# A change to a kernel

A Trainium2 kernel in raw Bass. Each change is traced through the code before it is run; then its result is given, and at the end why.

## The inputs

From the reference program:

~~~python
kernel_name = 'mk_xattn_ffn_d2_seqx_r8_ea6d0d'
~~~

The reference program's inputs, by name, type and shape:

~~~text
x: float32 [128, 64, 128]
ctx_1024: float32 [128, 64, 128]
L0_xattn_wq: float32 [128, 128]
L0_xattn_wk: float32 [128, 128]
L0_xattn_wv: float32 [128, 128]
L0_xattn_wo: float32 [128, 128]
L0_xattn_rel_bias: float32 [32, 16]
L0_ffn_gate_w: float32 [15, 128]
L0_ffn_fc1_w: float32 [15, 256, 128]
L0_ffn_fc1_b: float32 [15, 256]
L0_ffn_geglu_mult: float32 [15, 128]
L0_ffn_fc2_w: float32 [15, 128, 128]
L0_ffn_fc2_b: float32 [15, 128]
L0_ffn_s_fc1_w: float32 [512, 128]
L0_ffn_s_fc1_b: float32 [512]
L0_ffn_s_geglu_mult: float32 [256]
L0_ffn_s_fc2_w: float32 [128, 256]
L0_ffn_s_fc2_b: float32 [128]
L1_xattn_wq: float32 [16, 128, 8]
L1_xattn_bq: float32 [16, 8]
L1_xattn_wk: float32 [16, 128, 8]
L1_xattn_bk: float32 [16, 8]
L1_xattn_wv: float32 [16, 128, 8]
L1_xattn_bv: float32 [16, 8]
L1_xattn_wo: float32 [128, 128]
L1_xattn_bo: float32 [128]
L1_ffn_gate_w: float32 [16, 128]
L1_ffn_w_gate_up: float32 [16, 128, 128]
L1_ffn_w_down: float32 [16, 64, 128]
L1_ffn_shared_w_gate: float32 [352, 128]
L1_ffn_shared_w_up: float32 [352, 128]
L1_ffn_shared_w_down: float32 [128, 352]
L1_ffn_shared_gate_w: float32 [1, 128]
~~~

## The kernel

This version passes the check below. Parts that the changes do not touch are left out, as marked.

~~~python
import math
from contextlib import ExitStack
import numpy as np
import concourse.bass as bass
from concourse import mybir
ALU = mybir.AluOpType
ACT = mybir.ActivationFunctionType
AX = mybir.AxisListType
F32 = mybir.dt.float32
F32R = mybir.dt.float32r
U32 = mybir.dt.uint32
P = 128
B, S, D = 128, 64, 128
H, DH = 16, 8
HQ, HJ = 4, 4
NC = 4
TOK = B * S
TILES = TOK // P
HP = H // 2
AT = 2
AN = AT * P
AG = TILES // AT
FT = 4
FN = FT * P
FG = TILES // FT
NE = 16
ROWS = 64
EPS = 1e-5
NB = (17, 11)
NCOMB = (15, 11)
TOPK = (3, 2)
LOGITS = (15, 17)
EXPERTS = (15, 16)
NBUCKET = 32
def add(k, n):
    return k + n if n else k
def at_least(engine, sem, value):
    if isinstance(value, int) and value <= 0:
        return
    engine.wait_ge(sem, value)
def stand_alone(engine, mem):
    engine.sem_inc(mem.tick, 1)
class Turn:
    def __init__(self, k, u):
        self.k, self.u = k, u
    def __add__(self, n):
        v = self.u + n
        return Turn(add(self.k, v // 2), v % 2)
    def times(self, per, extra=0):
        return add(self.k * (2 * per), per * self.u + extra)
    def loads(self, per):
        return add(self.k * (16 * per), 16 * per)
def run_groups(engine, groups, emit, start=0):
    emit(Turn(start, 0), True, False)
    emit(Turn(start, 1), False, False)
    with engine.Fori(start + 1, start + groups // 2 - 1) as k:
        emit(Turn(k, 0), False, False)
        emit(Turn(k, 1), False, False)
    k = start + groups // 2 - 1
    emit(Turn(k, 0), False, False)
    emit(Turn(k, 1), False, True)
class Memory:
    def __init__(self, nc, ctx):
        def sb(name, shape, dt=F32):
            return ctx.enter_context(nc.sbuf_tensor(name, shape, dt))
        self.ident = sb("ident", [P, P])
        self.iota = sb("iota", [P, NE])
        self.minus_half = sb("minus_half", [P, FT])
        self.bias = sb("bias", [P, H * S])
        self.rel = sb("rel", [NBUCKET, H])
        self.buckets = sb("buckets", [NBUCKET, 2 * S - 1])
        self.stage = sb("stage", [P, max(NB) * P])
        self.wq, self.wk, self.wv, self.wo = (sb(n, [P, D]) for n in ("wq", "wk", "wv", "wo"))
        self.bqk = sb("bqk", [P, 2])
        self.bv, self.bo = sb("bv", [P, D]), sb("bo", [P, D])
        self.x = sb("x", [P, 2, AT, D])
# ... lines 77 to 83 left out
        self.rstd = sb("rstd", [P, FT])
        self.xcT = sb("xcT", [P, 2 * AN])
        self.qk = sb("qk", [P, 2, 2 * AN], F32R)
        self.kstage = sb("kstage", [P, HJ, AN], F32R)
        self.qst = sb("qst", [P, 2, HJ * AT, 2, P], F32R)
        self.kst = sb("kst", [P, 2, HQ, HJ, AN], F32R)
        self.vst = sb("vst", [P, 2, 2 * AT * HP, 32])
        self.probs = sb("probs", [P, 2, H * S])
        self.rowmax = sb("rowmax", [P, 2, H])
        self.probsT = sb("probsT", [P, 2, 4 * P])
        self.o_sb = sb("o_sb", [P, 2 * AN])
        self.rden = sb("rden", [P, AT * HP, 2])
        self.onorm = sb("onorm", [P, AN])
        self.oT = sb("oT", [P, AN])
        nb = max(NB)
        self.wg = [sb(f"wg{i}", [P, nb, P], F32R) for i in range(2)]
        self.wu = [sb(f"wu{i}", [P, nb, P], F32R) for i in range(2)]
        self.wd = [sb(f"wd{i}", [P, nb, P], F32R) for i in range(2)]
        self.b2 = [sb(f"b2{i}", [ROWS, D], F32R) for i in range(2)]
        self.stack = self.wd[1][:, 0:4 * HJ, :].rearrange("p (i c j) m -> p i c j m", i=2, c=2)
        self.sel = sb("sel", [ROWS, max(NCOMB), P], F32R)
        self.bgu = sb("bgu", [P, 2, nb])
        self.mult = sb("mult", [P, nb])
        self.gateT = sb("gateT", [P, max(LOGITS)])
        def ps(name, banks):
            return ctx.enter_context(nc.psum_tensor(name, [P, banks * 512], F32))
        self.banks = [ps(f"bank{i}", n) for i, n in enumerate((2, 2, 1, 1, 1, 1))]
def constants(nc, mem, dram, sem):
    loaded, bias_summed, bias_ready, zeroed, values_set = (
        sem[n] for n in ("const_loaded", "bias_summed", "bias_ready", "zeroed", "values_set"))
    BIAS_FIRST = 40
    def sync(sp):
        sp.dma_start(mem.rel[:], dram["rel_bias"]).then_inc(loaded, 16)
        sp.dma_start(mem.buckets[:], dram["buckets"]).then_inc(loaded, 16)
        sp.dma_start(mem.ident[:], dram["ident"]).then_inc(loaded, 16)
        sp.dma_start(mem.iota[:], dram["iota"]).then_inc(loaded, 16)
    def tensor(pe, part):
        pe.wait_ge(loaded, 64)
        keys = range(BIAS_FIRST) if part == 0 else range(BIAS_FIRST, S)
        for s in keys:
            for b in range(2):
                last = nc.tensor.matmul(mem.banks[0][b * S:(b + 1) * S, s * H:(s + 1) * H],
                                        mem.buckets[:, S - 1 - s:2 * S - 1 - s], mem.rel[:], start=True, stop=True)
        last.then_inc(bias_summed, 1)
    def scalar(act):
        act.wait_ge(bias_summed, 2)
        nc.scalar.copy(mem.bias[:].rearrange("p (h s) -> p h s", h=H),
                       mem.banks[0][:, :].rearrange("p (s h) -> p h s", h=H)).then_inc(bias_ready, 1)
    def gpsimd(pool):
        nc.gpsimd.memset(mem.minus_half[:], -0.5).then_inc(zeroed, 1)
        nc.gpsimd.memset(mem.kst[:].bitcast(F32), 0.0).then_inc(zeroed, 1)
        nc.gpsimd.memset(mem.qst[:].bitcast(F32), 0.0).then_inc(zeroed, 1)
        pool.wait_ge(zeroed, 1)
    def vector(dve):
        nc.vector.memset(mem.vst[:], 0.0).then_inc(values_set, 1)
        dve.wait_ge(values_set, 1)
        for h2 in range(2):
            nc.vector.memset(mem.vst[h2 * S:(h2 + 1) * S, :, :, 16 + 8 * h2:24 + 8 * h2], 1.0)\
                .then_inc(values_set, 1)
        dve.wait_ge(values_set, 3)
    return dict(sync=sync, tensor=tensor, scalar=scalar, gpsimd=gpsimd, vector=vector)
def attention(nc, sem, once, mem, dram, layer, x_dram, out_dram, x_ready, beside):
    BASE = layer * (AG // 2)
# ... lines 147 to 152 left out
    tr_done, xcT_ready = sem("tr_done"), sem("xcT_ready")
    qk_done, qk_hi, qk_lo = sem("qk_done"), sem("qk_hi"), sem("qk_lo")
    v_done, v_ready = sem("v_done"), sem("v_ready")
    scores_done, scores_read, max_ready, shifted = sem("scores_done"), sem("scores_read"), sem("max_ready"), sem("shifted")
# ... lines 157 to 159 left out
    y_done, res_biased, added = sem("y_done"), sem("res_biased"), sem("added")
    scores, pT_ps, o_ps, tp_v, qk_ps, tail = mem.banks
    WEIGHTS = (5, 5 + 8)[layer]
    xt = x_dram.rearrange("(g t p) d -> p g t d", t=AT, p=P)
    ct = dram["ctx"].rearrange("(g t p) d -> p g t d", t=AT, p=P)
    ot = out_dram.rearrange("(g t p) d -> p g t d", t=AT, p=P)
    def group_of(ap, turn):
        g = turn.times(1, -layer * AG)
        if isinstance(g, int):
            return ap[:, g, :, :]
        return ap[:, bass.ds(g, 1), :, :].rearrange("p a t d -> p (a t) d")
    def exists(turn):
        return not isinstance(turn.k, int) or 0 <= turn.times(1, -2 * BASE) < AG
# ... lines 173 to 187 left out
    def opening(turn):
        return layer == 0 and isinstance(turn.k, int) and turn.times(1) == 0
    def sync(sp, part):
        def load_x(h):
            at_least(sp, xn_ready, h.times(1, -1))
            stand_alone(sp, mem)
            sp.dma_start(mem.x[:, h.u], group_of(xt, h)).then_inc(x_loaded[h.u], 16)
        def load_ctx(h):
            at_least(sp, tr_done, h.times(1, -1))
            stand_alone(sp, mem)
            sp.dma_start(mem.ctx[:, h.u], group_of(ct, h)).then_inc(ctx_loaded[h.u], 16)
        def load_res(h):
            at_least(sp, added, h.times(1, -1))
            stand_alone(sp, mem)
            sp.dma_start(mem.xres[:, h.u], group_of(xt, h)).then_inc(res_loaded[h.u], 16)
        def spread_keys(h):
            if opening(h):
                sp.wait_ge(once["zeroed"], 2)
            at_least(sp, k_staged, h.times(2, 2))
            stand_alone(sp, mem)
            at_least(sp, scores_done, h.times(2 * AT, -2 * AT))
            stand_alone(sp, mem)
            for h4 in range(HQ):
                rows = slice(32 * h4, 32 * h4 + 32)
                sp.dma_start(mem.kst[rows, h.u, h4, :, :].bitcast(F32), mem.kstage[rows, :, :].bitcast(F32))\
                    .then_inc(k_spread[h.u], 16)
        def store(h):
            at_least(sp, added, h.times(1, 1))
            stand_alone(sp, mem)
            sp.dma_start(group_of(ot, h), mem.xnew[:, h.u]).then_inc(stored[h.u], 16)
        def load_weights():
            for n, t in (("wq", mem.wq), ("wk", mem.wk), ("wv", mem.wv), ("wo", mem.wo)):
                sp.dma_start(t[:], dram[f"{n}{layer}"]).then_inc(w_loaded, 16)
            if layer:
                sp.dma_start(mem.bqk[:], dram["bqk"]).then_inc(w_loaded, 16)
                sp.dma_start(mem.bv[:], dram["bv"].to_broadcast([P, D])).then_inc(w_loaded, 16)
                sp.dma_start(mem.bo[:], dram["bo"].to_broadcast([P, D])).then_inc(w_loaded, 16)
            sp.dma_start(mem.stage[:, 0:4 * HJ * P], dram["stack"]).then_inc(w_loaded, 16)
        if part == 0 and layer:
            for s, v in x_ready["first"]:
# ... lines 228 to 231 left out
        if part == 0:
            load_weights()
        def step(g):
            if exists(g + 3):
                load_x(g + 3)
                load_ctx(g + 3)
            if exists(g + 1):
                spread_keys(g + 1)
            if exists(g + -2):
                store(g + -2)
            if exists(g):
                load_res(g)
        run_steps(sp, step, "sync", part)
    def tensor(pe, part):
        def transposes(h):
            at_least(pe, xn_ready, h.times(1, 1))
            at_least(pe, ctx_loaded[h.u], h.loads(1))
            at_least(pe, v_ready, h.times(1))
            for t in range(AT):
                nc.tensor.transpose(tp_v[:, t * P:(t + 1) * P], mem.xn[:, h.u, t, :], mem.ident[:])
            for t in range(AT):
                last = nc.tensor.transpose(tp_v[:, AN + t * P:AN + (t + 1) * P], mem.ctx[:, h.u, t, :], mem.ident[:])
            last.then_inc(tr_done, 1)
        def project_qk(h):
            at_least(pe, xcT_ready, h.times(1, 1))
            at_least(pe, q_placed, h.times(2))
            nc.tensor.matmul(qk_ps[:, 0:AN], mem.wq[:], mem.xcT[:, 0:AN], start=True, stop=True)
            nc.tensor.matmul(qk_ps[:, AN:2 * AN], mem.wk[:], mem.xcT[:, AN:2 * AN], start=True, stop=True)\
                .then_inc(qk_done, 1)
        def stack(h, n):
            if n == 0:
                at_least(pe, qk_hi, h.times(1, 1))
                at_least(pe, qk_lo, h.times(1, 1))
            elif n < 3:
                at_least(pe, k_staged, h.times(2, n))
            else:
                at_least(pe, q_placed, h.times(2, 1))
            i = 1 - n // 2
            for jj in range(2):
                out = qk_ps[:, jj * AN:(jj + 1) * AN]
                for part in range(2):
                    last = nc.tensor.matmul(out, mem.stack[:, i, part, 2 * (n % 2) + jj, :],
                                            mem.qk[:, part, i * AN:(i + 1) * AN], start=(part == 0), stop=(part == 1))
            last.then_inc(stacked, 1)
        def project_v(h):
            at_least(pe, xcT_ready, h.times(1, 1))
            for b in range(2 * AT):
                for h2 in range(2):
                    last = nc.tensor.matmul(tp_v[h2 * S:(h2 + 1) * S, b * 64:(b + 1) * 64],
                                            mem.xcT[:, AN + b * S:AN + (b + 1) * S],
                                            mem.wv[:, h2 * 64:(h2 + 1) * 64], start=True, stop=True)
            last.then_inc(v_done, 1)
        def score(g, t):
            if opening(g):
                pe.wait_ge(once["bias_ready"], 1)
            at_least(pe, q_placed, g.times(2, 2))
            at_least(pe, k_spread[g.u], g.loads(HQ))
            for half in range(2):
                at_least(pe, shifted if layer else scores_read, g.times(2 * AT, 2 * t - 1 + half - layer * AG))
                for j in range(half * HJ // 2, (half + 1) * HJ // 2):
                    for b in range(2):
                        last = nc.tensor.matmul(scores[:, j * 256:(j + 1) * 256], mem.qst[:, g.u, j * AT + t, b, :],
                                                mem.kst[:, g.u, :, j, t * P + b * S:t * P + (b + 1) * S],
                                                start=(b == 0), stop=(b == 1))
                last.then_inc(scores_done, 1)
        def transpose_probs(g, t):
            at_least(pe, exp_done, g.times(AT, t + 1))
            for half in range(2):
                at_least(pe, pT_ready, g.times(2 * AT, 2 * t - 1 + half))
                for i in range(4):
                    hp = 4 * half + i
                    last = nc.tensor.transpose(pT_ps[:, hp * P:(hp + 1) * P],
                                               mem.probs[:, t, hp * P:(hp + 1) * P], mem.ident[:])
                last.then_inc(pT_done, 1)
# ... lines 306 to 318 left out
        def back_o(g):
            at_least(pe, o_ready, g.times(1, 1))
            at_least(pe, added, g.times(1))
            for i in range(2 * AT):
                last = nc.tensor.transpose(tail[:, i * P:(i + 1) * P], mem.o_sb[:, i * P:(i + 1) * P], mem.ident[:])
            last.then_inc(oT_back, 1)
        def transpose_o(g):
            at_least(pe, normed, g.times(1, 1))
            for t in range(AT):
                last = nc.tensor.transpose(tail[:, t * P:(t + 1) * P], mem.onorm[:, t * P:(t + 1) * P], mem.ident[:])
            last.then_inc(oT_done, 1)
        def project_o(g):
            at_least(pe, oT_ready, g.times(1, 1))
            for t in range(AT):
                last = nc.tensor.matmul(tail[:, AN + t * P:AN + (t + 1) * P], mem.oT[:, t * P:(t + 1) * P],
                                        mem.wo[:], start=True, stop=True)
            last.then_inc(y_done, 1)
        if part:
            pe.wait_ge(w_loaded, 16 * WEIGHTS)
            pe.wait_ge(stack_ready, layer + 1)
            if layer:
                pe.wait_ge(w_scaled, 2)
        def step(g):
            if exists(g + 1):
                project_qk(g + 1)
            if exists(g):
                score(g, 0)
            if exists(g + -2):
                transpose_o(g + -2)
            if exists(g + -1):
                transpose_probs(g + -1, 1)
            if exists(g + -2):
                project_o(g + -2)
            if exists(g + 1):
                stack(g + 1, 0)
                project_v(g + 1)
                stack(g + 1, 1)
            if exists(g + -1):
                values(g + -1, 1)
            if exists(g + 1):
                stack(g + 1, 2)
            if exists(g):
                score(g, 1)
            if exists(g + 1):
                stack(g + 1, 3)
            if exists(g):
                transpose_probs(g, 0)
            if exists(g + 2):
                transposes(g + 2)
            if exists(g + -1):
                back_o(g + -1)
            if exists(g):
                values(g, 0)
        run_steps(pe, step, "tensor", part)
    def scalar(act, part):
        def copy_xcT(h):
            at_least(act, tr_done, h.times(1, 1))
            at_least(act, v_done, h.times(1))
            nc.scalar.copy(mem.xcT[:], tp_v[:]).then_inc(xcT_ready, 1)
        def split_high(h):
            at_least(act, qk_done, h.times(1, 1))
            at_least(act, stacked, h.times(4))
            if layer:
                nc.scalar.activation(mem.qk[:, 0, 0:AN], qk_ps[:, 0:AN], ACT.Identity, bias=mem.bqk[:, 0:1])
                nc.scalar.activation(mem.qk[:, 0, AN:2 * AN], qk_ps[:, AN:2 * AN], ACT.Identity,
                                     bias=mem.bqk[:, 1:2]).then_inc(qk_hi, 1)
            else:
                nc.scalar.copy(mem.qk[:, 0, :], qk_ps[:]).then_inc(qk_hi, 1)
        def stage_keys(h, n):
            at_least(act, stacked, h.times(4, n + 1))
            p = h + -1
            if n == 0 and not (isinstance(p.k, int) and p.k < 0):
                at_least(act, k_spread[p.u], p.loads(HQ))
            nc.scalar.copy(mem.kstage[:, 2 * n:2 * n + 2, :].rearrange("p j t -> p (j t)"), qk_ps[:]).then_inc(k_staged, 1)
        def exponentials(g, t):
            if layer:
                at_least(act, shifted, g.times(2 * AT, 2 * t + 2 - AG))
            else:
                at_least(act, shifted, g.times(2 * AT - 1, 2 * t + 1))
                if t == 0:
                    at_least(act, shifted_beside, g.times(1, 1))
            nc.scalar.activation(mem.probs[:, t, :], mem.probs[:, t, :], ACT.Exp).then_inc(exp_done, 1)
        def copy_pT(g, t):
            at_least(act, pv_done, g.times(AT, t))
            for half in range(2):
                at_least(act, pT_done, g.times(2 * AT, 2 * t + half + 1))
                nc.scalar.copy(mem.probsT[:, half, :], pT_ps[:, half * 512:(half + 1) * 512]).then_inc(pT_ready, 1)
        def copy_o(g):
            at_least(act, pv_done, g.times(AT, AT))
            at_least(act, oT_back, g.times(1))
            nc.scalar.copy(mem.o_sb[:], o_ps[:]).then_inc(o_ready, 1)
        def copy_oT(g):
            at_least(act, oT_done, g.times(1, 1))
            at_least(act, y_done, g.times(1))
            nc.scalar.copy(mem.oT[:], tail[:, 0:AN]).then_inc(oT_ready, 1)
        if part:
            act.wait_ge(w_loaded, 16 * WEIGHTS)
            nc.scalar.copy(mem.stack.rearrange("p i c j m -> p (i c j m)"), mem.stage[:, 0:4 * HJ * P])\
                .then_inc(stack_ready, 1)
        def place_queries(h, n):
            if opening(h):
                act.wait_ge(once["zeroed"], 3)
            at_least(act, stacked, h.times(4, 3 + n))
            at_least(act, scores_done, h.times(2 * AT, -2 * AT))
            src = qk_ps[:].rearrange("p (m b s) -> p m b s", b=2, s=S)
            for b in range(2):
                last = nc.scalar.copy(mem.qst[:, h.u, 2 * AT * n:2 * AT * (n + 1), b, b * S:(b + 1) * S],
                                      src[:, :, b, :])
            last.then_inc(q_placed, 1)
        def step(g):
            if exists(g + 1):
                split_high(g + 1)
            if exists(g + -2):
                copy_oT(g + -2)
            if exists(g + -1):
                copy_pT(g + -1, 1)
            if exists(g + 1):
                stage_keys(g + 1, 0)
                stage_keys(g + 1, 1)
            if exists(g):
                exponentials(g, 0)
            if exists(g + 1):
                place_queries(g + 1, 0)
            if exists(g + -1):
                copy_o(g + -1)
            if exists(g + 1):
                place_queries(g + 1, 1)
            if exists(g):
                copy_pT(g, 0)
            if exists(g + 2):
                copy_xcT(g + 2)
            if exists(g):
                exponentials(g, 1)
        run_steps(act, step, "scalar", part)
    def vector(dve, part):
        def layer_norm_stats(h):
            at_least(dve, x_loaded[h.u], h.loads(1))
            at_least(dve, xn_ready, h.times(1))
            for t in range(AT):
                last = nc.vector.bn_stats(mem.st[:, t, :], mem.x[:, h.u, t, :])
            last.then_inc(ln_chain, 1)
            dve.wait_ge(ln_chain, h.times(1, 1))
            stand_alone(dve, mem)
            for t in range(AT):
                last = nc.vector.bn_aggr(mem.mv[:, t, :], mem.st[:, t, :])
            last.then_inc(stats, 1)
        def split_low(h):
            at_least(dve, qk_hi, h.times(1, 1))
            hi = mem.qk[:, 0, :].bitcast(F32)
            if layer:
                for i in range(2):
                    part = slice(i * AN, (i + 1) * AN)
                    last = nc.vector.scalar_tensor_tensor(mem.qk[:, 1, part], qk_ps[:, part], mem.bqk[:, i:i + 1],
                                                          hi[:, part], ALU.add, ALU.subtract)
            else:
                last = nc.vector.tensor_tensor(mem.qk[:, 1, :], qk_ps[:], hi, ALU.subtract)
            last.then_inc(qk_lo, 1)
        def halves(tile, half):
            return tile.rearrange("p (k h s) -> p k h s", k=2, s=S)[:, half]
        def add_bias(g, t, half):
            if opening(g):
                dve.wait_ge(once["bias_ready"], 1)
            at_least(dve, scores_done, g.times(2 * AT, 2 * t + half + 1))
            at_least(dve, pT_done, g.times(2 * AT, 2 * t - 2))
            cols = slice(half * 512, (half + 1) * 512)
            nc.vector.tensor_tensor(mem.probs[:, t, cols], scores[:, cols], mem.bias[:, cols], ALU.add)\
                .then_inc(scores_read, 1)
        def row_max(g, t, half):
            n = g.times(2 * AT, 2 * t + half + 1)
            if layer:
                at_least(dve, scores_done, n)
                at_least(dve, pT_done, g.times(2 * AT, 2 * t - 2))
                raw = halves(scores[:, :], half)
            else:
                dve.wait_ge(scores_read, n)
                raw = halves(mem.probs[:, t, :], half)
            nc.vector.tensor_reduce(mem.rowmax[:, t, half * H // 2:(half + 1) * H // 2], raw, AX.X, ALU.max)\
                .then_inc(max_ready, 1)
        def shift(g, t, half):
            dve.wait_ge(max_ready, g.times(2 * AT, 2 * t + half + 1))
            top = mem.rowmax[:, t, half * H // 2:(half + 1) * H // 2]
            raw = halves(scores[:, :] if layer else mem.probs[:, t, :], half)
            nc.vector.tensor_tensor(halves(mem.probs[:, t, :], half), raw, top.unsqueeze(2).to_broadcast([P, H // 2, S]),
                                    ALU.subtract).then_inc(shifted if layer else shifted_beside, 1)
        def place_values(h):
            at_least(dve, v_done, h.times(1, 1))
            at_least(dve, pv_done, h.times(AT, -AT))
            for h2 in range(2):
                part = slice(h2 * S, (h2 + 1) * S)
                src = tp_v[part, 0:AN].rearrange("p (b n d) -> p b n d", b=2 * AT, n=HP)
                to = mem.vst[part, h.u, :, h2 * DH:(h2 + 1) * DH].rearrange("p (b n) d -> p b n d", b=2 * AT)
                if layer:
                    bias = mem.bv[part, h2 * 64:(h2 + 1) * 64].rearrange("p (n d) -> p n d", n=HP)
                    last = nc.vector.tensor_tensor(to, src, bias.unsqueeze(1).to_broadcast([S, 2 * AT, HP, DH]), ALU.add)
                else:
                    last = nc.vector.tensor_copy(to, src)
            last.then_inc(v_ready, 1)
        def divide(g):
            at_least(dve, oT_back, g.times(1, 1))
            back = tail[:, :].rearrange("p (n k h d) -> p n k h d", n=AT * HP, k=2, h=2)
            nc.vector.reciprocal(mem.rden[:], back[:, :, 1, :, 0]).then_inc(rden_ready, 1)
            dve.wait_ge(rden_ready, g.times(1, 1))
            at_least(dve, oT_done, g.times(1))
            nc.vector.tensor_tensor(mem.onorm[:].rearrange("p (n h d) -> p n h d", n=AT * HP, h=2),
                                    back[:, :, 0, :, :], mem.rden[:].unsqueeze(3).to_broadcast([P, AT * HP, 2, DH]),
                                    ALU.mult).then_inc(normed, 1)
        def add_residual(g):
            at_least(dve, y_done, g.times(1, 1))
            if layer:
                at_least(dve, res_biased, g.times(1, 1 - AG))
            else:
                at_least(dve, res_loaded[g.u], g.loads(1))
            p = g + -2
            if not (isinstance(p.k, int) and p.k < 0):
                at_least(dve, stored[p.u], p.loads(1))
            nc.vector.tensor_tensor(mem.xnew[:, g.u].rearrange("p t d -> p (t d)"), tail[:, AN:2 * AN],
                                    mem.xres[:, g.u].rearrange("p t d -> p (t d)"), ALU.add).then_inc(added, 1)
        if layer and part == 0:
            dve.wait_ge(w_loaded, 16 * WEIGHTS)
            nc.vector.tensor_scalar(mem.wq[:], mem.wq[:], float(DH) ** -0.5, None, ALU.mult).then_inc(w_scaled, 1)
            nc.vector.tensor_scalar(mem.bqk[:, 0:1], mem.bqk[:, 0:1], float(DH) ** -0.5, None, ALU.mult)\
                .then_inc(w_scaled, 1)
            dve.wait_ge(w_scaled, 2)
        def soften(g, t):
            for half in range(2):
                if not layer:
                    add_bias(g, t, half)
            for half in range(2):
                row_max(g, t, half)
            for half in range(2):
                if layer or (t, half) == (0, 1):
                    shift(g, t, half)
# ... lines 551 to 566 left out
    def gpsimd(pool, part):
        def ln_scales(h):
            at_least(pool, stats, h.times(1, 1))
            at_least(pool, xn_ready, h.times(1))
            stand_alone(pool, mem)
            nc.gpsimd.tensor_scalar(mem.veps[:, 0:AT], mem.mv[:, 0:AT, 1], EPS, None, ALU.add).then_inc(pool_chain, 1)
            pool.wait_ge(pool_chain, h.times(1, 1))
            nc.gpsimd.tensor_tensor(mem.rstd[:, 0:AT], mem.veps[:, 0:AT], mem.minus_half[:, 0:AT], ALU.pow)\
                .then_inc(ln_scale, 1)
        def normalise(h):
            at_least(pool, ln_scale, h.times(1, 1))
            stand_alone(pool, mem)
            at_least(pool, tr_done, h.times(1, -1))
            stand_alone(pool, mem)
            for t in range(AT):
                last = nc.gpsimd.tensor_scalar(mem.xn[:, h.u, t, :], mem.x[:, h.u, t, :], mem.mv[:, t, 0:1],
                                               mem.rstd[:, t:t + 1], ALU.subtract, ALU.mult)
            last.then_inc(xn_ready, 1)
        def shift(g, t, half):
            at_least(pool, max_ready, g.times(2 * AT, 2 * t + half + 1))
            part = mem.probs[:, t, half * 512:(half + 1) * 512].rearrange("p (h s) -> p h s", s=S)
            top = mem.rowmax[:, t, half * H // 2:(half + 1) * H // 2]
            nc.gpsimd.tensor_tensor(part, part, top.unsqueeze(2).to_broadcast([P, H // 2, S]), ALU.subtract)\
                .then_inc(shifted, 1)
        def bias_residual(g):
            at_least(pool, res_loaded[g.u], g.loads(1))
            nc.gpsimd.tensor_tensor(mem.xres[:, g.u], mem.xres[:, g.u],
                                    mem.bo[:].unsqueeze(1).to_broadcast([P, AT, D]), ALU.add).then_inc(res_biased, 1)
        pool_chain = gp_chain
        if layer and part == 0:
            pool.wait_ge(w_loaded, 16 * WEIGHTS)
        def step(g):
            if exists(g + 2):
                ln_scales(g + 2)
                normalise(g + 2)
            if exists(g + -1) and layer:
                bias_residual(g + -1)
            if exists(g) and not layer:
                shift(g, 0, 0)
                shift(g, 1, 0)
                shift(g, 1, 1)
# ... lines 608 to 613 left out
def feed_forward(nc, ctx, mem, dram, layer, x_dram, out_dram, x_ready, beside):
    L = f"f{layer}_"
    def sem(name):
        return ctx.enter_context(nc.semaphore(L + name))
    def sb(name, shape, dt=F32):
        return mem_ff(name, shape, dt)
    def mem_ff(name, shape, dt):
        if name not in mem.ff:
            mem.ff[name] = mem.ctx_stack.enter_context(nc.sbuf_tensor("ff_" + name, shape, dt))
        return mem.ff[name]
    nb, ncomb, topk, nlog, nexp = NB[layer], NCOMB[layer], TOPK[layer], LOGITS[layer], EXPERTS[layer]
    act_fn = ACT.Silu if layer else ACT.Gelu
    biased = layer == 0
    w_staged, w_hi, w_lo, w_misc, w_mult, stage_scaled = (sem(n) for n in ("w_staged", "w_hi", "w_lo", "w_misc", "w_mult", "stage_scaled"))
# ... lines 628 to 639 left out
    def xT_of(h):
        return mem.xcT if isinstance(h.k, int) and h.times(1) == 0 else mem.o_sb
    def router_bank(h):
        return y1 if isinstance(h.k, int) and h.times(1) == 0 else tail
    xTh = sb("xTh", [P, 2, FN], F32R)
    xTl = sb("xTl", [P, 2, FN], F32R)
# ... lines 646 to 671 left out
    def group_of(ap, turn):
        g = turn.times(1)
        if isinstance(g, int):
            return ap[:, g, :, :]
        return ap[:, bass.ds(g, 1), :, :].rearrange("p a t d -> p (a t) d")
    def has_comb(b):
        return b < ncomb
    def two_ahead(g):
        return not (isinstance(g.k, int) and 2 * g.k + g.u + 2 >= FG)
    def slots(engine, per_slot):
        def step(g, first, last):
            for b in range(nb):
                per_slot(g, b, first, last)
        run_groups(engine, FG, step)
    def before(g, b, n):
        return (g, b - n) if b >= n else (g + -1, b - n + nb)
    def count(g, b, extra=0):
        return g.times(nb, b + extra)
    LAG = 3
    def buffer_free(engine, g, b):
        at_least(engine, down_done, count(g, b, 1 - (LAG if b >= nb % LAG else nb % LAG)))
    last_turn = Turn(FG // 2 - 1, 1)
    z = Turn(0, 0)
    SLOT_X, SLOT_LOGITS, SLOT_SHIFT, SLOT_EXP, SLOT_Y, SLOT_WEIGHTS, SLOT_COMB = 0, 1, 2, 3, 6, 5, min(nb - 1, 12)
    SLOT_STATS, SLOT_NORMALISE = ((3, 8), (12, 14))[nb > 12]
    ROUTE = ["largest", "shift", "sum_and_top", "inverse_and_places", "scale", "sum_of_top", "guard", "inverse_of_top",
# ... lines 698 to 701 left out
    STEPS = len(ROUTE) - 1
    SHIFTED = ROUTE.index("shift") + 1
    def sync(sp, at=None):
        def load(h):
            at_least(sp, xn_ready, h.times(1, -1))
            stand_alone(sp, mem)
            sp.dma_start(x[:, h.u], group_of(xt, h)).then_inc(x_loaded[h.u], 16)
        def load_res(h):
            at_least(sp, added, h.times(1, -1))
            stand_alone(sp, mem)
            sp.dma_start(xres[:, h.u], group_of(xt, h)).then_inc(res_loaded[h.u], 16)
        def store(h):
            at_least(sp, added, h.times(1, 1))
            stand_alone(sp, mem)
            sp.dma_start(group_of(ot, h), xnew[:, h.u]).then_inc(stored[h.u], 16)
        def load_weights(i):
# ... lines 718 to 726 left out
            if i < 3:
                sp.dma_start(mem.stage[:, 0:nb * P], dram[f"{('wg', 'wu', 'wd')[i]}{layer}"]).then_inc(w_staged, 16)
            else:
                if biased:
                    sp.dma_start(mem.stage[0:ROWS, 0:D], dram["b2"]).then_inc(w_staged, 16)
# ... lines 732 to 743 left out
        def step(g, first, last):
            if last:
                beside("sync", sp)
            if two_ahead(g):
                load(g + 2)
            load_res(g)
            if not first:
                store(g + -1)
        run_groups(sp, FG, step)
        store(last_turn)
    def tensor(pe, at=None):
        def three(out, w, cols, hi, lo, start, stop):
            nc.tensor.matmul(out, w[0][:, cols, :], hi, start=start, stop=False)
            nc.tensor.matmul(out, w[0][:, cols, :], lo, start=False, stop=False)
            return nc.tensor.matmul(out, w[1][:, cols, :], hi, start=False, stop=stop)
        def gate_up(g, b):
            if b == 0:
                at_least(pe, x_hi, g.times(1, 1))
                at_least(pe, x_lo, g.times(1, 1))
            n = b % 2 if nb % 2 == 0 else (b + g.u) % 2
            at_least(pe, act_done, count(g, b, -1))
            three(gate_ps[n], mem.wg, b, xTh[:, g.u], xTl[:, g.u], True, True).then_inc(gate_done, 1)
            at_least(pe, hidden, count(g, b, -1))
            three(up_ps[n], mem.wu, b, xTh[:, g.u], xTl[:, g.u], True, True).then_inc(up_done, 1)
        def router_weights(g, b):
            if b == 0:
                at_least(pe, combT_ready, g.times(1, 1))
            at_least(pe, hidden, count(g, b))
            nc.tensor.matmul(comb_ps[:, :], mem.sel[:, b, :], combT[:, g.u], start=True, stop=True)\
                .then_inc(comb_done, 1)
        def down(g, b):
            n = b % LAG
            at_least(pe, h_hi, count(g, b, 1))
            at_least(pe, h_lo, count(g, b, 1))
            if b == 0:
                at_least(pe, y_ready, g.times(1, -1))
                if biased:
                    nc.tensor.matmul(y_ps[g.u][:, :], mem.b2[0][:], combT[:, g.u], start=True, stop=False)
                    nc.tensor.matmul(y_ps[g.u][:, :], mem.b2[1][:], combT[:, g.u], start=False, stop=False)
            three(y_ps[g.u][:, :], mem.wd, b, hh[n], hl[n], b == 0 and not biased, b == nb - 1)\
                .then_inc(down_done, 1)
        def back_y(g):
            at_least(pe, y_ready, g.times(1, 1))
            at_least(pe, route, g.times(STEPS, 2 * STEPS + SHIFTED))
            for t in range(FT):
                last = nc.tensor.transpose(tail[:, t * P:(t + 1) * P], yT[:, t * P:(t + 1) * P], mem.ident[:])
            last.then_inc(y_back, 1)
        def back_last_but_one(g):
            at_least(pe, y_ready, g.times(1, 1))
            for t in range(FT):
                last = nc.tensor.transpose(tail[:, t * P:(t + 1) * P], yT[:, t * P:(t + 1) * P], mem.ident[:])
            last.then_inc(y_back, 1)
        def transpose_x(h):
            bank = router_bank(h)
            at_least(pe, xn_ready, h.times(1, 1))
            at_least(pe, combT_ready, h.times(1))
            for t in range(FT):
                last = nc.tensor.transpose(bank[:, t * P:(t + 1) * P], xn[:, t, :], mem.ident[:])
            last.then_inc(xT_done, 1)
        def logits(h):
            bank = router_bank(h)
            at_least(pe, xT_ready, h.times(1, 1))
            for t in range(FT):
                last = nc.tensor.matmul(bank[:, t * 32:t * 32 + nlog], xT_of(h)[:, t * P:(t + 1) * P],
                                        mem.gateT[:, 0:nlog], start=True, stop=True)
            last.then_inc(logits_done, 1)
        def transpose_comb(h):
            at_least(pe, added, h.times(1, -1))
            at_least(pe, comb_ready, h.times(1, 1))
            stand_alone(pe, mem)
            bank = router_bank(h)
            for t in range(FT):
                last = nc.tensor.transpose(bank[0:ROWS, t * P:(t + 1) * P], comb2[:, t, :], mem.ident[:])
            last.then_inc(combT_done, 1)
        if at is not None:
            if at == AG - 1:
                transpose_x(z)
            if at == AG:
                pe.wait_ge(w_misc, 16 * (3 if biased else 1))
                logits(z)
            return
# ... lines 825 to 854 left out
    def scalar(act, at=None):
        def activate(g, b):
            n = (b + g.u) % 2
            at_least(act, gate_done, count(g, b, 1))
            at_least(act, hidden, count(g, b, -1))
            if biased:
                nc.scalar.activation(activated[:, n], gate_ps[n], act_fn, bias=mem.bgu[:, 0, b:b + 1])\
                    .then_inc(act_done, 1)
            else:
                nc.scalar.activation(activated[:, n], gate_ps[n], act_fn).then_inc(act_done, 1)
        def high(g, b):
            n = (b + g.u) % 2
            at_least(act, hidden, count(g, b, 1))
            buffer_free(act, g, b)
            nc.scalar.copy(hh[b % LAG], hid[:, n]).then_inc(h_hi, 1)
        def copy_y(g):
            at_least(act, down_done, g.times(nb, nb))
            at_least(act, y_back, g.times(1))
            nc.scalar.copy(yT, y_ps[g.u][:, :]).then_inc(y_ready, 1)
        def copy_xT(h):
            at_least(act, xT_done, h.times(1, 1))
            at_least(act, logits_done, h.times(1))
            at_least(act, x_lo, h.times(1))
            nc.scalar.copy(xT_of(h)[:], router_bank(h)[:, :]).then_inc(xT_ready, 1)
        def high_x(h):
            act.wait_ge(xT_ready, h.times(1, 1))
            at_least(act, up_done, h.times(nb, -nb))
            nc.scalar.copy(xTh[:, h.u], xT_of(h)[:]).then_inc(x_hi, 1)
        def route_exponentials(h):
            at_least(act, route, h.times(STEPS, SHIFTED))
            nc.scalar.activation(pexp[:, :, 0:nexp], z17[:, :, 0:nexp], ACT.Exp).then_inc(route_exp, 1)
        def shared_gate(h):
            at_least(act, route, h.times(STEPS, SHIFTED))
            nc.scalar.activation(comb[:, :, NE:NE + 1], z17[:, :, NE:NE + 1], ACT.Tanh, scale=0.5)\
                .then_inc(route_gate, 1)
        def copy_combT(h):
            at_least(act, combT_done, h.times(1, 1))
            at_least(act, down_done, h.times(nb, 1 - 2 * nb))
            at_least(act, comb_done, h.times(ncomb, -ncomb))
            nc.scalar.copy(combT[:, h.u], router_bank(h)[0:ROWS, :]).then_inc(combT_ready, 1)
        def high_weights(i):
            act.wait_ge(w_staged, 16 * (i + 1 + (i == 3 and biased)))
            if i == 2 and biased:
                act.wait_ge(stage_scaled, 1)
            if i < 3:
                w = (mem.wg, mem.wu, mem.wd)[i]
                nc.scalar.copy(w[0][:, 0:nb, :].rearrange("p b f -> p (b f)"), mem.stage[:, 0:nb * P]).then_inc(w_hi, 1)
                return
            if biased:
                nc.scalar.copy(mem.b2[0][:], mem.stage[0:ROWS, 0:D])
            nc.scalar.copy(mem.sel[:, 0:ncomb, :].rearrange("r b f -> r (b f)"), mem.stage[0:ROWS, D:D + ncomb * P])\
                .then_inc(w_hi, 1)
# ... lines 907 to 939 left out
    def vector(dve, at=None):
# ... lines 941 to 953 left out
        def normalise(h):
            at_least(dve, ln_scale, h.times(1, 1))
            at_least(dve, xT_done, h.times(1))
            for t in range(FT):
                last = nc.vector.tensor_scalar(xn[:, t, :], x[:, h.u, t, :], mem.mv[:, t, 0:1],
                                               mem.rstd[:, t:t + 1], ALU.subtract, ALU.mult)
            last.then_inc(xn_ready, 1)
        def route_step(h, n):
            name = ROUTE[n]
            def rows(column, width):
                return column.to_broadcast([P, FT, width])
# ... lines 965 to 1024 left out
        def multiply(g, b, last):
# ... lines 1026 to 1029 left out
            if has_comb(b):
                if biased:
                    nc.vector.scalar_tensor_tensor(product[n], up_ps[n], mem.bgu[:, 1, b:b + 1], activated[:, n],
                                                   ALU.add, ALU.mult).then_inc(hidden_scaled, 1)
                else:
                    nc.vector.tensor_tensor(product[n], up_ps[n], activated[:, n], ALU.mult)\
# ... lines 1036 to 1041 left out
            else:
                nc.vector.scalar_tensor_tensor(hid[:, n], up_ps[n], mem.bgu[:, 1, b:b + 1], activated[:, n],
                                               ALU.add, ALU.mult).then_inc(hidden, 1)
        def router_steps(g, b, place):
            if b == SLOT_SHIFT:
                route_step(g + 1, place)
            n = 2 * (b - SLOT_WEIGHTS) + place
            if 0 <= n < len(ROUTE) - SHIFTED:
                route_step(g + 1, SHIFTED + n)
        def add_residual(g):
            at_least(dve, y_back, g.times(1, 1))
            at_least(dve, res_loaded[g.u], g.loads(1))
            p = g + -2
            if not (isinstance(p.k, int) and p.k < 0):
                at_least(dve, stored[p.u], p.loads(1))
            nc.vector.tensor_tensor(xnew[:, g.u].rearrange("p t d -> p (t d)"), tail[:, :],
                                    xres[:, g.u].rearrange("p t d -> p (t d)"), ALU.add).then_inc(added, 1)
        def constant_columns():
            nc.vector.memset(comb[:], 0.0).then_inc(w_mult, 1)
            nc.vector.memset(pexp[:], -1.0).then_inc(w_mult, 1)
            dve.wait_ge(w_mult, 2)
            if layer == 0:
                nc.vector.memset(comb[:, :, NE - 1:NE], 1.0).then_inc(w_mult, 1)
                dve.wait_ge(w_mult, 3)
# ... lines 1066 to 1113 left out
    def gpsimd(pool, at=None):
        def ln_scales(h):
            at_least(pool, stats, h.times(1, 1))
            at_least(pool, xn_ready, h.times(1))
            stand_alone(pool, mem)
            nc.gpsimd.tensor_scalar(mem.veps[:], mem.mv[:, :, 1], EPS, None, ALU.add).then_inc(pool_chain, 1)
            pool.wait_ge(pool_chain, h.times(1, 1))
            nc.gpsimd.tensor_tensor(mem.rstd[:], mem.veps[:], mem.minus_half[:], ALU.pow).then_inc(ln_scale, 1)
        def low_x(h):
            at_least(pool, x_hi, h.times(1, 1))
            nc.gpsimd.tensor_tensor(xTl[:, h.u], xT_of(h)[:], xTh.bitcast(F32)[:, h.u], ALU.subtract).then_inc(x_lo, 1)
        def low(g, b):
            n = (b + g.u) % 2
            at_least(pool, h_hi, count(g, b, 1))
            buffer_free(pool, g, b)
            nc.gpsimd.tensor_tensor(hl[b % LAG], hid[:, n], hh[b % LAG].bitcast(F32), ALU.subtract).then_inc(h_lo, 1)
        if at is not None:
            if at == AG - 3:
# ... lines 1132 to 1137 left out
        def slot(g, b, first, last):
            low(g, b)
            if not last:
                if b == SLOT_X + 1:
                    low_x(g + 1)
            if b == SLOT_STATS and two_ahead(g):
                ln_scales(g + 2)
            if last and b == nb - 2:
                beside("gpsimd", pool)
# ... lines 1147 to 1149 left out
def decoder_kernel(nc, dram, out):
    with ExitStack() as ctx:
        mem = Memory(nc, ctx)
        mem.ff, mem.ctx_stack = {}, ctx
        mem.tick = ctx.enter_context(nc.semaphore("tick"))
        once = {n: ctx.enter_context(nc.semaphore(n))
# ... lines 1156 to 1159 left out
        def shared(name):
            if name not in named:
                named[name] = ctx.enter_context(nc.semaphore("attn_" + name))
            return named[name]
        def beside_first(name, engine, n):
            if n == -2 and name == "tensor":
                setup[name](engine, 1)
            if n == -1 and name == "scalar":
                setup[name](engine)
            if n >= AG - 4:
                f0[name](engine, n)
        def beside_second(name, engine, n):
            if n >= AG - 4:
                f1[name](engine, n)
        def before_second(name, engine):
            a1[name](engine, 0)
# ... lines 1176 to 1180 left out
        def phases(engine, name):
            if name == "tensor":
                setup[name](engine, 0)
            elif name != "scalar":
                setup[name](engine)
            a0[name](engine, 0)
            a0[name](engine, 1)
            f0[name](engine)
            a1[name](engine, 1)
            f1[name](engine)
        @block.sync
        def _(sp):
            phases(sp, "sync")
            for s, v in out_ready["all"]:
                sp.wait_ge(s, v)
        @block.tensor
        def _(pe):
            phases(pe, "tensor")
        @block.scalar
        def _(act):
            phases(act, "scalar")
        @block.vector
        def _(dve):
            phases(dve, "vector")
        @block.gpsimd
        def _(pool):
            phases(pool, "gpsimd")
def bucket_table():
    rel = S - 1 - np.arange(2 * S - 1)
    half, exact, far = NBUCKET // 2, NBUCKET // 4, 128
    dist = np.abs(rel)
    log = np.log((np.maximum(dist, 1) / exact).astype(np.float32)) / np.float32(math.log(far / exact))
    large = np.minimum(exact + (log * (half - exact)).astype(np.int32), half - 1)
    bucket = (rel > 0) * half + np.where(dist < exact, dist, large)
    return (np.arange(NBUCKET)[:, None] == bucket[None, :]).astype(np.float32)
def stacking():
    m = np.zeros((P, 2, 2, HJ, P), np.float32)
    for h4 in range(HQ):
        for c in range(NC):
            for d in range(DH):
                for j in range(HJ):
                    row, col = h4 * 32 + d * HJ + j, h4 * 32 + c * DH + d
                    m[row, 0, c % 2, j, col] = 1.0
                    m[row, 1, c // 2, j, col] = 1.0
    return m.reshape(P, -1)
def selection(layer):
    sel = np.zeros((ROWS, NCOMB[layer], P), np.float32)
    for b in range(NCOMB[layer]):
        for f in range(P):
            e = b if layer == 0 else (2 * b + f // 64 if b < 8 else NE)
            sel[e, b, f] = sel[32 + e, b, f] = 1.0
    return sel
def layout(inp):
    a = {k: np.asarray(v) for k, v in inp.items()}
    c = np.ascontiguousarray
    def qk_order(w):
        return c(w.reshape(-1, HJ, HQ, DH).transpose(0, 2, 3, 1).reshape(-1, D))
    def heads_last(w):
        return w.transpose(1, 0, 2).reshape(D, H * DH)
    def pairs_apart(w):
        return c(w.reshape(-1, HP, 2, DH).transpose(0, 2, 1, 3).reshape(-1, D))
# ... lines 1242 to 1249 left out
    F = 128
# ... lines 1251 to 1265 left out
    def filled(w):
        return np.concatenate([w, np.zeros((3 * P - w.shape[0], D), np.float32)])
# ... lines 1268 to 1274 left out
    t["iota"] = np.tile(np.arange(NE, dtype=np.float32), (P, 1))
# ... lines 1276 to 1279 left out
def kernel(**inputs):
# ... lines 1281 to 1284 left out
    for name, a in layout(inputs).items():
        arrays[f"in_{name}"] = a
        dram[name] = nc.dram_tensor(f"in_{name}", a.shape, mybir.dt.from_np(a.dtype), kind="ExternalInput").ap()
    for name, shape in (("x1", (TOK, D)), ("x2", (TOK, D)), ("x3", (TOK, D))):
        dram[name] = nc.dram_tensor(name, shape, F32, kind="Internal").ap()
    out = nc.dram_tensor("out", (TOK, D), F32, kind="ExternalOutput").ap()
# ... lines 1291 to 1294 left out
~~~

## The check

Each version is built for the chip and then run in the instruction-level simulator with its race detector on. The run must end, and the outputs must be finite and agree with the reference within bounds. A version can fail by a data race, a semaphore race, a deadlock, NaN or inf, wrong values, a read of memory that it has not written, or a refusal by the build. The simulator fills memory that was never written with NaN and refuses most reads of bytes that still belong to an earlier tile. The race detector takes semaphore waits and drains, with what follows from them, as order. Queue order serves between TensorE's matmuls and transposes, except in the row-tile case below; on another engine it does not order a compute instruction's write after an earlier compute instruction's read, whatever the distance. It also counts as data races, when nothing orders them, two engines on one PSUM bank and 32-partition quadrant, reads included; two matmuls from different row tiles of one tiling mode into one bank and quadrant; and two Pool instructions in which different Q7 cores both read or both write the same 16 partitions, the cores being counted from each operand's start partition. A wait on an engine's compute instruction covers its earlier compute instructions. Most reads of SBUF or PSUM bytes last written under another tensor's name are refused, padding included.

## Change 1, to the kernel above

~~~diff
--- before.py
+++ after.py
@@ -259,12 +259,12 @@
             nc.tensor.matmul(qk_ps[:, AN:2 * AN], mem.wk[:], mem.xcT[:, AN:2 * AN], start=True, stop=True)\
                 .then_inc(qk_done, 1)
         def stack(h, n):
-            if n == 0:
-                at_least(pe, qk_hi, h.times(1, 1))
-                at_least(pe, qk_lo, h.times(1, 1))
-            elif n < 3:
+            if n % 2 == 0:
+                at_least(pe, qk_hi, h.times(2, n // 2 + 1))
+                at_least(pe, qk_lo, h.times(2, n // 2 + 1))
+            if 0 < n < 3:
                 at_least(pe, k_staged, h.times(2, n))
-            else:
+            elif n == 3:
                 at_least(pe, q_placed, h.times(2, 1))
             i = 1 - n // 2
             for jj in range(2):
@@ -347,10 +347,11 @@
                 transpose_o(g + -2)
             if exists(g + -1):
                 transpose_probs(g + -1, 1)
+            if exists(g + 1):
+                stack(g + 1, 0)
             if exists(g + -2):
                 project_o(g + -2)
             if exists(g + 1):
-                stack(g + 1, 0)
                 project_v(g + 1)
                 stack(g + 1, 1)
             if exists(g + -1):
@@ -359,10 +360,10 @@
                 stack(g + 1, 2)
             if exists(g):
                 score(g, 1)
+            if exists(g):
+                transpose_probs(g, 0)
             if exists(g + 1):
                 stack(g + 1, 3)
-            if exists(g):
-                transpose_probs(g, 0)
             if exists(g + 2):
                 transposes(g + 2)
             if exists(g + -1):
@@ -379,11 +380,12 @@
             at_least(act, qk_done, h.times(1, 1))
             at_least(act, stacked, h.times(4))
             if layer:
-                nc.scalar.activation(mem.qk[:, 0, 0:AN], qk_ps[:, 0:AN], ACT.Identity, bias=mem.bqk[:, 0:1])
-                nc.scalar.activation(mem.qk[:, 0, AN:2 * AN], qk_ps[:, AN:2 * AN], ACT.Identity,
-                                     bias=mem.bqk[:, 1:2]).then_inc(qk_hi, 1)
+                for i in (1, 0):
+                    part = slice(i * AN, (i + 1) * AN)
+                    nc.scalar.activation(mem.qk[:, 0, part], qk_ps[:, part], ACT.Identity, bias=mem.bqk[:, i:i + 1])\
+                        .then_inc(qk_hi, 1)
             else:
-                nc.scalar.copy(mem.qk[:, 0, :], qk_ps[:]).then_inc(qk_hi, 1)
+                nc.scalar.copy(mem.qk[:, 0, :], qk_ps[:]).then_inc(qk_hi, 2)
         def stage_keys(h, n):
             at_least(act, stacked, h.times(4, n + 1))
             p = h + -1
@@ -441,10 +443,10 @@
                 place_queries(g + 1, 0)
             if exists(g + -1):
                 copy_o(g + -1)
+            if exists(g):
+                copy_pT(g, 0)
             if exists(g + 1):
                 place_queries(g + 1, 1)
-            if exists(g):
-                copy_pT(g, 0)
             if exists(g + 2):
                 copy_xcT(g + 2)
             if exists(g):
@@ -463,16 +465,16 @@
                 last = nc.vector.bn_aggr(mem.mv[:, t, :], mem.st[:, t, :])
             last.then_inc(stats, 1)
         def split_low(h):
-            at_least(dve, qk_hi, h.times(1, 1))
             hi = mem.qk[:, 0, :].bitcast(F32)
             if layer:
-                for i in range(2):
+                for n, i in enumerate((1, 0)):
                     part = slice(i * AN, (i + 1) * AN)
-                    last = nc.vector.scalar_tensor_tensor(mem.qk[:, 1, part], qk_ps[:, part], mem.bqk[:, i:i + 1],
-                                                          hi[:, part], ALU.add, ALU.subtract)
+                    at_least(dve, qk_hi, h.times(2, n + 1))
+                    nc.vector.scalar_tensor_tensor(mem.qk[:, 1, part], qk_ps[:, part], mem.bqk[:, i:i + 1],
+                                                   hi[:, part], ALU.add, ALU.subtract).then_inc(qk_lo, 1)
             else:
-                last = nc.vector.tensor_tensor(mem.qk[:, 1, :], qk_ps[:], hi, ALU.subtract)
-            last.then_inc(qk_lo, 1)
+                at_least(dve, qk_hi, h.times(2, 2))
+                nc.vector.tensor_tensor(mem.qk[:, 1, :], qk_ps[:], hi, ALU.subtract).then_inc(qk_lo, 2)
         def halves(tile, half):
             return tile.rearrange("p (k h s) -> p k h s", k=2, s=S)[:, half]
         def add_bias(g, t, half):
~~~

### Trace

1. The diff, in order.
- `stack`: n=0 now waits for `qk_hi` and `qk_lo` at `h.times(2, 1)`, and n=2 waits for both at `h.times(2, 2)`. `k_staged` stays for n=1,2 and `q_placed` for n=3.
- Tensor step: `stack(g + 1, 0)` moves ahead of `project_o(g + -2)`.
- Tensor step: `transpose_probs(g, 0)` moves ahead of `stack(g + 1, 3)`.
- `split_high`: layer 1 does keys (i=1), then queries (i=0), each adding 1 to `qk_hi`. Layer 0 adds 2 with one copy.
- Scalar step: `copy_pT(g, 0)` moves ahead of `place_queries(g + 1, 1)`.
- `split_low`: layer 1 does keys after `qk_hi` 1, then queries after 2, adding 1 to `qk_lo` each time. Layer 0 waits for 2 and adds 2.
- Buffers: `mem.qk`, and `qk_ps`, which is `mem.banks[4]`: one bank, 512 fp32 columns, with AN = 256.

2. Do the counts agree? `h.times(2, e)` is `4k + 2u + e`.
- Layer 0, group 0: the copy takes `qk_hi` from 0 to 2. `stack(0)` waits for 1 and `stack(2)` for 2.
- Group 1: 2 to 4, waits 3 and 4.
- TILES is 64, so AG is 32. Group 31 is `Turn(15, 1)`: 62 to 64, waits 63 and 64.
- Layer 1 starts with `BASE = 16`, where `times(2, 1)` is 65. Layer 0 left 64, and the shared names from `shared` fit that continuation.
- Its first key activation gives 65 and its query activation 66.

Every printed waiter on `qk_hi` and `qk_lo` was rescaled. All increments of each semaphore come from one engine, so the counts hold.

3. Is an increment of 2 accepted on a compute instruction? The Trainium skill's overview says compute semaphores go by 1; it does not say that a build refuses 2. No printed line settles it, so a small doubt stays.

4. Layer 0 data. The single copy reads all of `qk_ps` and ends with `qk_hi` +2. `split_low` waits for the full +2, and its one subtraction adds 2 to `qk_lo`. `stack(0)` asking for +1 of `qk_lo` is therefore met only after the whole read. The matmul that overwrites `qk_ps` comes after both readers, so layer 0 closes on `.then_inc(qk_lo, 2)`.

5. Does moving `transpose_probs(g, 0)` and `copy_pT(g, 0)` make a cycle?
- The transposes wait for `exp_done`, which `exponentials(g, 0)` raises before `place_queries(g + 1, 0)` on the scalar queue.
- `pT_ready` at `g.times(4, -1)` and `g.times(4, 0)` comes from `copy_pT(g + -1, 1)`, earlier in the scalar step.
- `copy_pT(g, 0)` waits for `pv_done` `g.times(2)`, raised by `values(g + -1, 1)`, which the tensor queue issues before `score(g, 1)`.
- `stack(g + 1, 3)` needs `q_placed` from `place_queries(g + 1, 0)`, which is issued before `copy_pT`. `place_queries(g + 1, 1)` then needs the fourth `stacked`.

Between them, `copy_o(g + -1)` needs `oT_back` at `(g-1).times(1)`, which is group g-2's `back_o`, one step back. No cycle in these.

6. Does `stack(g + 1, 0)` ahead of `project_o(g + -2)` make one? `split_high(g + 1)` is first on the scalar queue and needs only `qk_done` and the previous `stacked`. `split_low(g + 1)` is on the vector queue, whose step order is left out. If `add_residual(g + -2)`, waiting for `y_done`, stood ahead of `split_low`, there would be a cycle. The printed lines do not show that order, so nothing is concluded.

7. Layer 1, group 0 (`Turn(16, 0)`), vector against scalar. The scalar queue issues:
- activation i=1: reads `qk_ps[:, 256:512]`, `qk_hi` to 65.
- activation i=0: reads `qk_ps[:, 0:256]`, `qk_hi` to 66.

The vector engine does `at_least(dve, qk_hi, h.times(2, n + 1))` with n=0, which is 65, and then reads `qk_ps[:, 256:512]`. Is anything placed between that read and the scalar i=0 read? The wait covers only the first activation. The second scalar activation waits for nothing from the vector engine. Both read all 128 partitions of one bank, at different columns. The PSUM page of the Trainium skill says ScalarE-read with VectorE-read in one bank and quadrant collides even at disjoint columns, and the check counts reads too. Nothing orders the pair: the former wait for the one `qk_hi` increment after both activations was what kept them apart.

8. Layer 1, same group, tensor against both readers. `stack(h, 0)` waits for `qk_hi` 65 and `qk_lo` 65, then runs:
- `out = qk_ps[:, jj * AN:(jj + 1) * AN]` for jj 0 and 1, with `start=(part == 0)`.

jj=0 writes columns 0 to 255, exactly the query projection. Who has read those columns by then? `qk_lo` 65 means only that the vector key half is finished. The scalar i=0 activation (`qk_hi` 66) and the vector i=0 instruction (`qk_lo` 66) may still be ahead. The wait for 66 comes only with n=2, two writes of the bank later. The intervening `stack(h, 1)` waits for `k_staged`. Scalar queue order puts `stage_keys` after activation i=0, but that does not protect `stack(0)`.

So the matmul writes query columns that two engines still have to read. The vector query half has `dve.wait_ge` for 66 and runs after its key half, so it can easily come after the overwrite, subtracting the stacked keys instead of the query projection. This recurs in each of layer 1's 32 groups.

9. Do the operands stay legal? `mem.bqk[:, i:i + 1]` is a [P, 1] scalar written before use, and only one PSUM input appears in `scalar_tensor_tensor`. `mem.qk[:, 0, part]` for keys is complete at `qk_hi` 65, and `stack(0)` and `stack(1)` read only i=1. The SBUF side of the split is sound; only the shared bank is not.

10. Weighing. The layer 0 counts and data hold. Layer 1 has at least two unordered accesses to `qk_ps`: the vector key read beside the scalar query read, and `stack(h, 0)` writing over query columns before either engine has read them. No wait orders either pair, so a race detector that goes by semaphore order should report them, ahead of any value comparison. The remaining doubts are the unseen vector step order and the increment of 2. The forecast is a data race on the `qk_ps` bank in layer 1.

Verdict before the run: it fails with a data race (chance of passing: 3 in 100).

### Result

The version failed with a data race.

~~~text
PsumBankConflict: PSUM bank conflict (core 0): DVE READ(bank4) and the earlier Activation READ(bank4) both use PSUM bank 6, partitions 0-31, and nothing orders them: the earlier instruction is Activation instruction #1147 and engine DVE is only synchronized with Activation instructions through #1146.
Prior Instruction I-7574 : ACT Activation out=[dt.float32r@qk_set:[[1024, 128], [1, 256]]] in=[dt.float32@bank4_set:[[512, 128], [1, 256]], dt.float32@bqk_set:[[2, 128], [1, 1]], 1, 0] func=ActivationFunctionType.Identity  update:S[attn_qk_hi]++1
Current Instruction I-10444 : DVE TensorScalarPtr wait:S[attn_qk_hi]>=65 out=[dt.float32r@qk_set+768:[[1024, 128], [1, 256]]] in=[dt.float32@bank4_set+256:[[512, 128], [1, 256]], dt.float32@bqk_set+1:[[2, 128], [1, 1]], dt.float32@qk_set+256:[[1024, 128], [1, 256]]] op0=AluOpType.add reverse0=False op1=AluOpType.subtract reverse1=False apply_transpose=False is_tensor_scalar_addr=False is_scalar_tensor_tensor=True is_tensor_tensor_scan=False negate_second_output=False  update:S[attn_qk_lo]++1
~~~

## Trying a fix

Step 7 found this: Activation I-7574 (#1147, queries) and DVE I-10444 (keys, `attn_qk_hi` >= 65, ordered through #1146) both read bank4. A repair must supply full-count waits: both activations before the subtractions, and both subtractions before `stack(h, 0)` overwrites the bank.

~~~diff
--- before.py
+++ after.py
@@ -260,7 +260,7 @@
                 .then_inc(qk_done, 1)
         def stack(h, n):
-            if n % 2 == 0:
-                at_least(pe, qk_hi, h.times(2, n // 2 + 1))
-                at_least(pe, qk_lo, h.times(2, n // 2 + 1))
+            if n == 0:
+                at_least(pe, qk_hi, h.times(2, 2))
+                at_least(pe, qk_lo, h.times(2, 2))
             if 0 < n < 3:
                 at_least(pe, k_staged, h.times(2, n))
@@ -468,7 +468,7 @@
             hi = mem.qk[:, 0, :].bitcast(F32)
             if layer:
-                for n, i in enumerate((1, 0)):
+                at_least(dve, qk_hi, h.times(2, 2))
+                for i in (1, 0):
                     part = slice(i * AN, (i + 1) * AN)
-                    at_least(dve, qk_hi, h.times(2, n + 1))
                     nc.vector.scalar_tensor_tensor(mem.qk[:, 1, part], qk_ps[:, part], mem.bqk[:, i:i + 1],
                                                    hi[:, part], ALU.add, ALU.subtract).then_inc(qk_lo, 1)
~~~

In layer 1 group 0, the vector engine now waits for `qk_hi` 66 and `stack(h, 0)` for `qk_lo` 66, so every read of the bank precedes its overwrite. Counts stay at two per group, and the key-first order and moved steps remain. The left-out vector step order could still deadlock layer 1 behind the moved `stack(g + 1, 0)`, but layer 0 seems to have run that order, so passing is likely. Chance of passing: 88 in 100.

The patched version passed the check.

The run confirms that full counts separate the reads and the overwrite; it was not run on a chip. It tests both hunks together. "A repair must supply full-count waits: both activations before the subtractions" is too strong: ordering the vector key half before the query activation would also separate them. Given up are the two readers' overlap and the early release of `stack(h, 0)`: no printed wait uses the half counts any more, while the moved steps stay. The forecast's deadlock doubt rested on left-out lines.

## Why change 1 failed

The rule that reads by two engines conflict on one bank × quadrant comes from the message and the Trainium skill's PSUM page. Before the change, one increment after both activations and one after both subtractions kept these accesses apart.

The fault could occur on a chip too: that page measured such reads raising `PSUM_COLLISION` (status 1004), mostly with wrong data. Whether the two reads overlap in this kernel on a chip was not tested.

The trace in hindsight. The forecast was right; step 7 decided it and named the reported pair.

Step 8 is false in "subtracting the stacked keys instead of the query projection": the code computes `qk_ps` plus `mem.bqk` minus `hi`, so overwritten bank contents would be the minuend, and `hi` is what is subtracted. Its second fault, `stack(h, 0)` released at 65 over query columns, stands in the code but was not reported, and the patched version does not have it.

The failing run reached layer 1, so the build took the increment of 2 (step 3); the patched version keeps it and passed. The patched version also keeps the step reorderings, which settles step 6, a doubt resting on the left-out vector order. Step 5 relied on the left-out body of `values`.

To carry over. When one completion increment that covered two instructions on a PSUM bank is split in two, check each early waiter against the other instruction's access to the same bank and quadrant, reads and disjoint columns included.
